# A change to a kernel

A Trainium2 kernel in raw Bass. Each change is traced through the code before it is run; then its result is given, and at the end why.

## The inputs

The reference program's inputs, by name, type and shape:

~~~text
x: float32 [8, 256, 512]
ctx_2048: float32 [8, 256, 512]
L0_xattn_ssm_kernel: float32 [32, 512]
L0_xattn_D: float32 [32]
L0_ffn_w1: float32 [2048, 512]
L0_ffn_b1: float32 [2048]
L0_ffn_w2: float32 [512, 2048]
L0_ffn_b2: float32 [512]
L1_xattn_context_lens: int32 [1]
L1_xattn_Wq: float32 [512, 512]
L1_xattn_bq: float32 [512]
L1_xattn_gq: float32 [512]
L1_xattn_Wk: float32 [512, 512]
L1_xattn_bk: float32 [512]
L1_xattn_gk: float32 [512]
L1_xattn_Wv: float32 [512, 512]
L1_xattn_bv: float32 [512]
L1_xattn_Wk_img: float32 [512, 512]
L1_xattn_bk_img: float32 [512]
L1_xattn_gk_img: float32 [512]
L1_xattn_Wv_img: float32 [512, 512]
L1_xattn_bv_img: float32 [512]
L1_xattn_Wo: float32 [512, 512]
L1_xattn_bo: float32 [512]
L1_ffn_wa: float32 [512, 16]
L1_ffn_rg: float32 [16, 512, 256]
L1_ffn_rgb: float32 [16, 256]
L1_ffn_rw1: float32 [16, 512, 256]
L1_ffn_rb1: float32 [16, 256]
L1_ffn_rw2: float32 [16, 256, 512]
L1_ffn_rb2: float32 [16, 512]
L1_ffn_sg: float32 [2, 512, 256]
L1_ffn_sgb: float32 [2, 256]
L1_ffn_sw1: float32 [2, 512, 256]
L1_ffn_sb1: float32 [2, 256]
L1_ffn_sw2: float32 [2, 256, 512]
L1_ffn_sb2: float32 [2, 512]
~~~

## The kernel

This version passes the check below. Parts that the changes do not touch are left out, as marked.

~~~python
from contextlib import ExitStack, contextmanager
import numpy as np
import concourse.bass as bass
from concourse import mybir
from concourse.alu_op_type import AluOpType as ALU
ACT = mybir.ActivationFunctionType
AX = mybir.AxisListType
F32 = mybir.dt.float32
BF16 = mybir.dt.bfloat16
I32 = mybir.dt.int32
U32 = mybir.dt.uint32
P = 128
B, S, D = 8, 256, 512
TOK = B * S
NT = TOK // P
# ... lines 16 to 29 left out
        self.engine, self.sem, self.start, self.n, self.i, self.per = engine, sem, 0, 0, None, 0
# ... lines 31 to 96 left out
        sem = k.semaphore
# ... lines 98 to 213 left out
        sem = k.semaphore
# ... lines 215 to 423 left out
        sem = k.semaphore
# ... lines 425 to 529 left out
        sem = lambda name: k.semaphore(("f_" + name))
# ... lines 531 to 856 left out
def stage_keys_values(k, ahead, qw, ow, vectors, ks, v_hi, v_lo, x_mean, x_rstd, qs, kb, k_hi, k_lo):
    nc = k.nc
    with ExitStack() as ctx:
# ... lines 860 to 877 left out
        sem = lambda name: k.semaphore(("k_" + name))
# ... lines 879 to 894 left out
        splits = lambda i: sum(1 if is_key(j) else TPB for j in range(1, i + 1))
        stores = lambda i: sum(KEY_INCS for j in range(i % 2, i + 1, 2) if is_key(j))
# ... lines 897 to 951 left out
        def _(act):
            def split_source(i):
# ... lines 954 to 958 left out
                else:
                    if batch(i):
                        act.wait_ge(k_psum, 2 * (ITEMS.index(("q", batch(i) - 1)) + 1))
# ... lines 962 to 1103 left out
        def _(pe):
# ... lines 1105 to 1138 left out
            def turn_x(b):
                for t in range(TPB):
                    pe.wait_ge(xn_ready, b * TPB + t + 1)
                    if b:
                        pe.wait_ge(c_low, splits(ITEMS.index(("q", b - 1)) - 1) + t + 1)
# ... lines 1144 to 1190 left out
        sem = lambda name: k.semaphore(("at_" + name))
        b_loaded, dve_step, maxes_zeroed, stat_done = (sem(n) for n in ("bl", "dve", "mz", "sd"))
        s_psum, max_read, maxes_ready, m_psum, maxT_ready, st_psum, exped, p_high, p_low, o_psum, o_read = (
            sem(n) for n in ("sp", "mr", "mx", "mp", "mt", "stp", "ex", "ph", "pl", "op", "od"))
# ... lines 1195 to 1474 left out
                pe.matmul(psP[1][:, 0:S], k.ones[:, :], diag[:, :, :].rearrange("p t q -> p (t q)"), start=True, stop=True)\
                  .then_inc(r_psum, 1)
            def turn_out(c):
                pe.wait_ge(o_read, (c + 1) * G)
                if c:
                    pe.wait_ge(y_added, c * TPB)
                if queried(c + 3):
                    pe.wait_ge(squared, (nth(c + 3) + 1) * 2 * DC)
                for t in range(TPB):
                    for d in range(DC):
                        last = pe.transpose(psP[t][:, d * P:(d + 1) * P], o[c % 2][:, t, d * P:(d + 1) * P], k.ident[:, :])
                    last.then_inc(ot_psum, 1)
            def project(c, t, h):
                if h == 0:
                    pe.wait_ge(ot_low, c * TPB + t + 1)
                    if c == 0:
                        pe.wait_ge(bias_low, 1)
                    if t and queried(c + 3):
                        pe.wait_ge(normed, (nth(c + 3) + 1) * DC)
                    pe.matmul(psP[t][:, :], ones_b[:, :], bo_parts[:, :], start=True, stop=False)
                for d in (2 * h, 2 * h + 1):
                    last = three_products(pe, psP[t][:, :], [a[:, d, t * P:(t + 1) * P] for a in (o_hi, o_lo)],
                                          [ow[:, s, d, :] for s in range(2)], False, d == DC - 1)
                if h:
                    last.then_inc(y_psum, 1)
            for b, u in STEPS:
                g = b * G + u
                if unit(g):
                    transposed_scores(g)
                if unit(g + 2):
                    scores(g + 2)
                if unit(g + 1):
                    turn_maxes(g + 1)
                if unit(g - 2):
                    values(g - 2)
                if u in (2, 3) and queried(b + 2):
                    turn_x(b, nth(b + 2), u - 2)
                for c in range(B):
                    if (b, u) == turn_step(c):
                        turn_out(c)
                    for t in range(TPB):
                        for h in range(2):
                            if (b, u) == project_step(c, t, h):
                                project(c, t, h)
                if u == 0 and queried(b + 1):
                    spread(b, nth(b + 1))
                if u == 4 and queried(b + 2):
                    q = nth(b + 2)
                    pe.wait_ge(x_low, q * TPB + 2)
                    query_highs(0, range(DC))
                    query_lows(0)
                    if b >= 2:
                        pe.wait_ge(y_added, (b - 1) * TPB)
                    elif q:
                        pe.wait_ge(normed, q * DC)
                    query_highs(1, range(2))
                if u == 5 and queried(b + 2):
                    query_highs(1, range(2, DC))
                    query_lows(1)
                    pe.wait_ge(squared, nth(b + 2) * 2 * DC + 2)
                    query_highs(2, range(DC))
                if u == 6 and queried(b + 2):
                    query_lows(2)
                    pe.wait_ge(squared, nth(b + 2) * 2 * DC + 4)
                    query_highs(3, range(DC))
                    query_lows(3)
                if u == 7 and queried(b + 2):
                    query_sums(g, nth(b + 2))
E_N = 16
SH_N = 2
FE = 256
F2 = FE // P
CHUNK = 256
ST = CHUNK // P
CH = TOK // CHUNK
BLK = 128
NBLK = (2 * TOK + E_N * (BLK - 1)) // BLK
FLOOR = 0.498
OWN_RAW = 3
LENT_RAW = 4
# ... lines 1555 to 1561 stand in the diff
EARLY = [CH - 2, CH - 1] + list(range(CH - 4))
# ... lines 1563 to 1569 stand in the diff
        sb = lambda name, shape, dt: ctx.enter_context(nc.sbuf_tensor(name, shape, dt))
        two = lambda name, shape, dt: [sb(f"{name}{i}", shape, dt) for i in range(2)]
        wa = sb("r_wa", [P, DC, E_N], F32)
        mean, var, tmp, rstd, gain, shift = (sb(f"r_{n}", [P, NT], F32) for n in ("mean", "var", "tmp", "rstd", "gain", "shift"))
        xn, xT = two("r_xn", [P, D], F32), two("r_xT", [P, DC, P], F32)
        rows = [sb(f"r_rows{i}", [P, 2, D], BF16) for i in range(SETS)]
        turned = [kept[q // ST][:, q % ST, :, :].rearrange("p s (c t) -> p s c t", c=DC) for q in range(SETS)]
        ex = sb("r_exp", [P, NT, E_N], F32)
        bias_raw = sb("r_braw", [P, D], F32)
        psX = [ctx.enter_context(nc.psum_tensor(f"ps_rx{i}", [P, D], F32)) for i in range(SETS)]
        psL = ctx.enter_context(nc.psum_tensor("ps_rl", [P, NT * E_N], F32))
        raw = [sb(f"r_raw{i}", [P, 1024], F32) for i in range(6)]
        w_loaded, w_high = [k.semaphore(f"r_w{i}") for i in range(6)], k.semaphore("r_whi")
        rows_high, rows_low = k.semaphore("r_rh"), k.semaphore("r_rl")
        dst = [(sgu, e, m) for e in range(SH_N) for m in range(2)] + [(sd, e, 0) for e in range(SH_N)]
        place = lambda n, s: (dst[n][0][:, s, dst[n][1], dst[n][2], :] if n < 4 else dst[n][0][:, s, dst[n][1], :])
        sem = lambda name: k.semaphore(("r_" + name))
        wa_loaded, dve_step, var_ready, rstd_ready, xn_ready, added, x_psum, xT_ready, x_high, x_low, logits, exped = (
            sem(n) for n in ("wa", "dve", "var", "rstd", "xn", "add", "xp", "xT", "xh", "xl", "log", "ex"))
        bias_zeroed, bias_loaded, bias_high, x_stored, scaled = (sem(n) for n in ("bz", "bl", "bh", "xst", "sca"))
        rows_stored, turned_stored = ([sem(f"{n}{i}") for i in range(SETS)] for n in ("rs", "ts"))
        block = ctx.enter_context(nc.Block())
        chunks = lambda a: a.rearrange("p (c t) -> p c t", c=DC)
        rows_dram = k.scratch["rows"].rearrange("(t p) d -> t p d", p=P)
        mid_dram = k.scratch["mid"].rearrange("(t p) d -> t p d", p=P)
        @block.sync
        def _(sp):
            sp.dma_start(wa[:, :, :], k.ins["L1_ffn_wa"].rearrange("(c p) e -> p c e", p=P)).then_inc(wa_loaded, 16)
            sp.wait_ge(bias_zeroed, 1)
            for at in (0, LO_AT, HI_AT):
                sp.dma_start(bias_raw[at:at + E_N, :], k.ins["L1_ffn_rb2"]).then_inc(bias_loaded, 16)
            for at in (0, LO_AT):
                sp.dma_start(bias_raw[at + E_N:at + E_N + SH_N, :], k.ins["L1_ffn_sb2"]).then_inc(bias_loaded, 16)
            for n in range(6):
                src = k.ins[("L1_ffn_sg", "L1_ffn_sw1")[dst[n][2]] if n < 4 else "L1_ffn_sw2"][dst[n][1], :, :]
                sp.dma_start(raw[n][:, :].rearrange("p (c n) -> p c n", c=D // P if n < 4 else F2),
                             src.rearrange("(c p) n -> p c n", p=P)).then_inc(w_loaded[n], 16)
            for t in range(NT):
                q = t % SETS
                sp.wait_ge(rows_low, t + 1)
                sp.dma_start(rows_dram[t, :, :], rows[q][:, :, :].rearrange("p s d -> p (s d)")).then_inc(rows_stored[q], 16)
                sp.wait_ge(x_low, t + 1)
                sp.dma_start(k.scratch["turned"][t, :, :], turned[q].rearrange("p s c t -> p (s c t)")).then_inc(turned_stored[q], 16)
                sp.wait_ge(added, t + 1)
                sp.dma_start(mid_dram[t, :, :], k.x[:, t, :]).then_inc(x_stored, 16)
            for q in range(SETS):
                sp.wait_ge(rows_stored[q], 16 * NT // SETS)
                sp.wait_ge(turned_stored[q], 16 * NT // SETS)
            sp.wait_ge(x_stored, 16 * NT)
        @block.gpsimd
        def _(pool):
            pool.memset(bias_raw[:, :], 0.0).then_inc(bias_zeroed, 1)
            pool.wait_ge(var_ready, 1)
            for tiles in (slice(0, FRONT), slice(FRONT, NT)):
                pool.tensor_tensor(rstd[:, tiles], var[:, tiles], k.pow_half[:, tiles], ALU.pow).then_inc(rstd_ready, 1)
            for n in range(6):
                pool.wait_ge(w_loaded[n], 16)
                pool.tensor_copy(place(n, 0), raw[n][:, :]).then_inc(w_high, 1)
            k.clear_retired(pool)
        @block.vector
        def _(dve):
            link = Link(dve, dve_step)
            mean_var(link, dve, stats, mean[:, :], var[:, :], tmp[:, :], LN_EPS)
            dve.sem_inc(var_ready, 1)
            def scales(n, tiles):
                dve.wait_ge(rstd_ready, n)
                dve.tensor_scalar(gain[:, tiles], rstd[:, tiles], 1.0, None, ALU.add).then_inc(scaled, 1)
                dve.scalar_tensor_tensor(shift[:, tiles], mean[:, tiles], -1.0, rstd[:, tiles], ALU.mult, ALU.mult).then_inc(scaled, 1)
            def normalise(t):
                if t >= 2:
                    dve.wait_ge(x_psum, t - 1)
                    dve.wait_ge(rows_low, t - 1)
                dve.tensor_scalar(xn[t % 2][:, :], k.x[:, t, :], mean[:, t:t + 1], rstd[:, t:t + 1], ALU.subtract, ALU.mult).then_inc(xn_ready, 1)
            def split(t):
                q = t % SETS
                dve.wait_ge(rows_high, t + 1)
                dve.tensor_tensor(rows[q][:, 1, :], xn[t % 2][:, :], rows[q][:, 0, :], ALU.subtract).then_inc(rows_low, 1)
                dve.wait_ge(x_high, t + 1)
                dve.tensor_tensor(turned[q][:, 1, :, :], chunks(psX[q][:, :]), turned[q][:, 0, :, :], ALU.subtract).then_inc(x_low, 1)
            def weight_lows(n):
# ... lines 1650 to 1680 left out
                    last = pe.matmul(psL[:, t * E_N:(t + 1) * E_N], xT[t % 2][:, c, :], wa[:, c, :], start=(c == 0), stop=(c == DC - 1))
                last.then_inc(logits, 1)
            pe.wait_ge(wa_loaded, 16)
            turn(0)
            turn(1)
            for t in range(NT):
                score(t)
                if t + 2 < NT:
                    turn(t + 2)
        @block.scalar
        def _(act):
            for t in range(NT):
                q = t % SETS
                act.wait_ge(xn_ready, t + 1)
                if t >= SETS:
                    act.wait_ge(rows_stored[q], 16 * (t // SETS))
                act.activation(rows[q][:, 0, :], xn[t % 2][:, :], ACT.Copy).then_inc(rows_high, 1)
                act.wait_ge(x_psum, t + 1)
                if t >= 2:
                    act.wait_ge(logits, t - 1)
                act.activation(xT[t % 2][:, :, :], chunks(psX[q][:, :]), ACT.Copy).then_inc(xT_ready, 1)
                if t >= SETS:
                    act.wait_ge(turned_stored[q], 16 * (t // SETS))
                act.activation(turned[q][:, 0, :, :], chunks(psX[q][:, :]), ACT.Copy).then_inc(x_high, 1)
                if t in (0, FRONT):
                    act.wait_ge(scaled, 2 if t == 0 else 4)
                act.activation(k.x[:, t, :], k.x[:, t, :], ACT.Identity, bias=shift[:, t:t + 1], scale=gain[:, t:t + 1]).then_inc(added, 1)
            act.wait_ge(logits, NT)
            act.activation(ex[:, :, :].rearrange("p t e -> p (t e)"), psL[:, :], ACT.Exp, scale=-1.0).then_inc(exped, 1)
            act.wait_ge(bias_loaded, 16 * 5)
            act.activation(down_bias[:, :], bias_raw[:, :], ACT.Copy).then_inc(bias_high, 1)
def stage_route_and_shared(k, xaff, sgu, sd, down_bias, xT, W, bias_rows, expert, token, target, weight, e_rows, e_yo, fetched, late_shares):
    nc = k.nc
    with ExitStack() as ctx:
        sb = lambda name, shape, dt: ctx.enter_context(nc.sbuf_tensor(name, shape, dt))
        two = lambda name, shape, dt: [sb(f"{name}{i}", shape, dt) for i in range(2)]
        spare = W[:, E_N - 2:E_N, :, :, :].rearrange("p e h c f -> p (e h c f)").bitcast(F32)
        taken = [0]
        def early(width, dt=F32):
            taken[0] += width
            a = spare[:, taken[0] - width:taken[0]]
            return a if dt is F32 else a.bitcast(dt)
        best = early(NT * 8).rearrange("p (t n) -> p t n", t=NT)
        index = early(NT * 8, U32).rearrange("p (t n) -> p t n", t=NT)
        indexf = early(NT * 8).rearrange("p (t n) -> p t n", t=NT)
        iota_e = sb("s_iota_e", [P, E_N], F32)
        table_of = lambda n=NT: early(n * E_N).rearrange("p (t e) -> p t e", e=E_N)
        shares = table_of()
        sharesT = sb("s_sharesT", [P, NT - 4, P], BF16)
        iota_j = sb("s_iota_j", [P, NBLK], F32)
        hot = [table_of() for i in range(2)]
        both = table_of()
        before = sb("s_before", [P, P], F32)
        pos = table_of()
        run = [table_of(NT + 1) for i in range(2)]
        blocks = [sb(f"s_blocks{i}", [P, E_N], F32) for i in range(2)]
        start = sb("s_start", [P, E_N], F32)
        slotf = sb("s_slotf", [P, 2, NT], F32)
        slots = sb("s_slots", [P, 2, NT], U32)
        entries = sb("s_entries", [P, 2, NT, 2], F32)
        table = sb("s_table", [NBLK, BLK, 2], F32)
        wf = two("s_wf", [P, NBLK], F32)
        targetf, wrap = sb("s_targetf", [P, NBLK], F32), sb("s_wrap", [P, NBLK], F32)
        total = sb("s_total", [P, NT], F32)
        warm = sb("s_warm", [P, 1], F32)
        x = sb("s_x", [P, ST, D], F32)
        gf = two("s_gf", [P, F2, CHUNK], F32)
        y_hi, y_lo = sb("s_yhi", [P, SH_N, F2, CHUNK], BF16), sb("s_ylo", [P, SH_N, F2, CHUNK], BF16)
        own_raw = [sb(f"s_raw{i}", [P, DC, FE], F32)[:, :, :] for i in range(OWN_RAW)]
        lent = W[:, E_N - 4:E_N, :, :, :].rearrange("p e h c f -> p (e h c f)").bitcast(F32)
        lent_raw = [lent[:, i * DC * FE:(i + 1) * DC * FE].rearrange("p (c f) -> p c f", c=DC) for i in range(2 * LENT_RAW)]
        LENT_END, SPARE_END = 2 * (E_N - 4), 2 * (E_N - 2)
        def place_of(n):
            if n < LENT_END:
                return n % RAW_N
            if n < SPARE_END:
                return RAW_N + n - LENT_END
            return (n - SPARE_END) % OWN_RAW
        def raw_at(n):
            place = place_of(n)
# ... lines 1761 to 1766 stand in the diff
        psR = ctx.enter_context(nc.psum_tensor("ps_sr", [P, 2, NT * E_N], F32))
        psG = [ctx.enter_context(nc.psum_tensor(f"ps_sg{i}", [P, F2, CHUNK], F32)) for i in range(2)]
        psU = [ctx.enter_context(nc.psum_tensor(f"ps_su{i}", [P, F2, CHUNK], F32)) for i in range(2)]
        psD = [ctx.enter_context(nc.psum_tensor(f"ps_sd{i}", [P, D], F32)) for i in range(ST)]
        psTab = ctx.enter_context(nc.psum_tensor("ps_stab", [P, 2, NBLK], F32))
        sem = lambda name: k.semaphore(("s_" + name))
        consts, both_ready, counted, dve_step, slots_ready, scattered = (sem(n) for n in ("co", "bo", "ct", "dve", "sl", "sc"))
        gu_psum, gelu_done, y_full, y_high, y_low, d_psum, d_added = (
            sem(n) for n in ("gu", "ge", "yf", "yh", "yl", "dp", "da"))
# ... lines 1776 to 1781 stand in the diff
        turned_dram = k.scratch["turned"].rearrange("(i s) p d -> i p s d", s=ST)
        mid_dram = k.scratch["mid"].rearrange("(t p) d -> t p d", p=P)
        table_dram = k.scratch["slots"]
        W_half = lambda n, h: W[:, n // 2, h, :, n % 2 * FE:(n % 2 + 1) * FE]
        rows_loaded, x_stored, late_loaded = fetched
        x_tile = lambda i, s: (x[:, s, :], e_yo[s], e_rows[s].bitcast(F32))[X_PLACE[i]]
        x_uses = lambda i: [n for n in range(i + 1) if X_PLACE[n] == X_PLACE[i]]
        experts_of = lambda i: range(FIRST_E[i], FIRST_E[i + 1])
        shares_of = lambda tile: late_shares[0:K_ROWS, tile - ST * LATE[0], :] if tile // ST in LATE else (
            sharesT[0:K_ROWS, tile if tile < ST * LATE[0] else tile - 2 * ST, :])
        turned_shares = lambda h: psD[h][:, :].bitcast(BF16).rearrange("p (t q) -> p t q", t=NT // 2)
        @block.sync
# ... lines 1794 to 1800 stand in the diff
                src = k.ins[("L1_ffn_rg", "L1_ffn_rw1")[n % 2]][n // 2, :, :].rearrange("(p c) f -> p c f", c=DC)
                sp.dma_start(raw_at(n), src).then_inc(raw_loaded[place_of(n)], 16)
            def load_x(i, s):
                if len(x_uses(i)) > 1:
                    sp.wait_ge(x_stored[s], 16 * (x_uses(i)[-2] + 1))
                sp.dma_start(x_tile(i, s), mid_dram[EARLY[i] * ST + s, :, :]).then_inc(x_loaded[X_PLACE[i]][s], 16)
            def store_x(i, s):
                sp.wait_ge(d_added, i * ST + s + 1)
                if i:
                    sp.wait_ge(x_stored[s], 16 * i)
                sp.dma_start(mid_dram[EARLY[i] * ST + s, :, :], x_tile(i, s)).then_inc(x_stored[s], 16)
            for n in range(RAW_N):
                load_raw(n)
            sp.wait_ge(table_set, 2)
            sp.dma_start(table_dram.rearrange("(j p) w -> j p w", p=BLK), table[:, :, :]).then_inc(table_stored, 16)
            sp.dma_start(bias_rows[0:E_N, 0:FE], k.ins["L1_ffn_rgb"]).then_inc(rows_got, 16)
            sp.dma_start(bias_rows[0:E_N, FE:], k.ins["L1_ffn_rb1"]).then_inc(rows_got, 16)
            for i in range(3):
                for s in range(ST):
                    load_x(i, s)
# ... lines 1821 to 1835 stand in the diff
            for s in range(ST):
                store_x(CN - 2, s)
            sp.wait_ge(gu_psum, (CN - 1) * SH_N)
            sp.dma_start(xT[0][:, :, :, :].rearrange("p s h d -> p s (h d)"), turned_dram[LATE[0], :, :, :]).then_inc(late_loaded, 16)
            for s in range(ST):
                sp.wait_ge(x_stored[s], 16 * (CN - 1))
            for s in range(ST):
                store_x(CN - 1, s)
            sp.wait_ge(rows_got, 32)
        @block.gpsimd
        def _(pool):
            pool.iota(iota_e[:, :], [[1, E_N]], base=0, channel_multiplier=0, allow_small_or_imprecise_dtypes=True).then_inc(consts, 1)
            pool.iota(iota_j[:, :], [[1, NBLK]], base=0, channel_multiplier=0, allow_small_or_imprecise_dtypes=True).then_inc(consts, 1)
            for s in range(2):
                pool.iota(entries[:, s, :, 0], [[P, NT]], base=s * TOK, channel_multiplier=1,
                          allow_small_or_imprecise_dtypes=True).then_inc(consts, 1)
            pool.affine_select(out=before[:, :], in_=k.ones[:, :], compare_op=ALU.is_gt, fill=0.0, base=0,
                               pattern=[[1, P]], channel_multiplier=-1).then_inc(consts, 1)
            pool.iota(table[:, :, 0], [[1, BLK]], base=2 * TOK, channel_multiplier=BLK,
                      allow_small_or_imprecise_dtypes=True).then_inc(table_set, 1)
            pool.memset(table[:, :, 1], 0.0).then_inc(table_set, 1)
            pool.memset(cols[:, :, :], 0.0).then_inc(cols_set, 1)
            pool.wait_ge(cols_set, 1)
            for at in (E_N, LO_AT + E_N):
                pool.memset(cols[:, :, at:at + SH_N], 1.0).then_inc(cols_set, 1)
            def gate_lows(e):
                pool.wait_ge(raw_high, 2 * e + 1)
                pool.tensor_tensor(W_half(2 * e, 1), raw_at(2 * e), W_half(2 * e, 0), ALU.subtract).then_inc(gate_low, 1)
            def scatter(n):
# ... lines 1865 to 1883 stand in the diff
        @block.vector
        def _(dve):
            link = Link(dve, dve_step)
            def gate(i, e):
                dve.wait_ge(gelu_done, i * SH_N + (e + 1))
                for f in range(F2):
                    last = dve.scalar_tensor_tensor(gf[e][:, f, :], psU[e][:, f, :],
                                                    k.vectors[:, ROWS["sb1"] + 2 * e + f:ROWS["sb1"] + 2 * e + f + 1],
                                                    gf[e][:, f, :], ALU.add, ALU.mult)
                last.then_inc(y_full, 1)
            def low_part(i, e):
                dve.wait_ge(y_high, i * SH_N + (e + 1))
                dve.tensor_tensor(y_lo[:, e, :, :], gf[e][:, :, :], y_hi[:, e, :, :], ALU.subtract).then_inc(y_low, 1)
            def hidden(i, e):
# ... lines 1898 to 1903 stand in the diff
            def add_sums(i):
                for s in range(ST):
                    dve.wait_ge(d_psum, i * ST + (s + 1))
                    dve.wait_ge(x_loaded[X_PLACE[i]][s], 16 * len(x_uses(i)))
                    dve.tensor_tensor(x_tile(i, s), x_tile(i, s), psD[s][:, :], ALU.add).then_inc(d_added, 1)
            for t in range(NT):
                link(dve.max(best[:, t, :], xaff[:, t, :]), wait=False)
            dve.wait_ge(dve_step, NT)
            for t in range(NT):
                link(dve.max_index(index[:, t, :], best[:, t, :], xaff[:, t, :]), wait=False)
            dve.wait_ge(dve_step, 2 * NT)
            link(dve.tensor_copy(indexf[:, :, :], index[:, :, :]))
            dve.wait_ge(consts, 5)
            for s in range(2):
                link(dve.tensor_tensor(hot[s][:, :, :], iota_e[:, :].unsqueeze(1).broadcast_to([P, NT, E_N]),
                                       indexf[:, :, s:s + 1].broadcast_to([P, NT, E_N]), ALU.is_equal))
            dve.tensor_tensor(both[:, :, :], hot[0][:, :, :], hot[1][:, :, :], ALU.add).then_inc(both_ready, 1)
            link(dve.tensor_tensor(total[:, :], best[:, :, 0], best[:, :, 1], ALU.add))
            link(dve.reciprocal(total[:, :], total[:, :]))
            for s in range(2):
                link(dve.tensor_tensor(entries[:, s, :, 1], best[:, :, s], total[:, :], ALU.mult))
            spread = lambda n: entries[:, n, :, 1].unsqueeze(2).broadcast_to([P, NT, E_N])
            link(dve.tensor_tensor(shares[:, :, :], hot[0][:, :, :], spread(0), ALU.mult), wait=False)
            link(dve.tensor_tensor(pos[:, :, :], hot[1][:, :, :], spread(1), ALU.mult))
            link(dve.tensor_tensor(shares[:, :, :], shares[:, :, :], pos[:, :, :], ALU.add))
            dve.wait_ge(cols_set, 3)
            link(dve.tensor_copy(cols[:, :, 0:E_N], shares[:, :, :]))
            link(dve.tensor_copy(cols[:, :, LO_AT:LO_AT + E_N], cols[:, :, 0:E_N]), wait=False)
            dve.tensor_tensor(cols[:, :, HI_AT:HI_AT + E_N], shares[:, :, :], cols[:, :, 0:E_N], ALU.subtract).then_inc(cols_ready, 1)
            dve.wait_ge(dve_step, link.at())
            hidden(0, 0)
            dve.wait_ge(counted, 1)
            link(dve.memset(run[0][:, 0:1, :], 0.0))
            link(dve.tensor_copy(run[0][:, 1:, :], psR[:, 1, :].rearrange("p (t e) -> p t e", e=E_N)))
            a, step = 0, 1
            while step <= NT:
                link(dve.tensor_tensor(run[1 - a][:, step:, :], run[a][:, step:, :], run[a][:, 0:NT + 1 - step, :], ALU.add))
                link(dve.tensor_copy(run[1 - a][:, 0:step, :], run[a][:, 0:step, :]))
                a, step = 1 - a, 2 * step
            link(dve.tensor_scalar(blocks[0][:, :], run[a][:, NT, :], 1.0 / BLK, (BLK - 1.0) / BLK - FLOOR, ALU.mult, ALU.add))
            link(dve.tensor_scalar(blocks[0][:, :], blocks[0][:, :], ROUND, ROUND, ALU.add, ALU.subtract))
            link(dve.tensor_copy(start[:, :], blocks[0][:, :]))
            hidden(0, 1)
            b, step = 0, 1
            while step < E_N:
                link(dve.tensor_tensor(blocks[1 - b][:, step:], blocks[b][:, step:], blocks[b][:, 0:E_N - step], ALU.add))
                link(dve.tensor_copy(blocks[1 - b][:, 0:step], blocks[b][:, 0:step]))
                b, step = 1 - b, 2 * step
            link(dve.tensor_tensor(start[:, :], blocks[b][:, :], start[:, :], ALU.subtract))
            link(dve.tensor_tensor(pos[:, :, :], psR[:, 0, :].rearrange("p (t e) -> p t e", e=E_N), run[a][:, 0:NT, :], ALU.add))
            link(dve.tensor_scalar(blocks[b][:, :], start[:, :], float(BLK), None, ALU.mult))
            link(dve.tensor_tensor(pos[:, :, :], pos[:, :, :], blocks[b][:, :].unsqueeze(1).broadcast_to([P, NT, E_N]), ALU.add))
            for s in range(2):
# ... lines 1957 to 1964 stand in the diff
                link(dve.tensor_copy(weight[:, :], psTab[:, 1, :]), wait=False)
                link(dve.tensor_copy(target[:, :], targetf[:, :]), wait=False)
                link(dve.tensor_scalar(wrap[:, :], targetf[:, :], float(TOK), float(TOK), ALU.is_ge, ALU.mult))
                link(dve.tensor_tensor(targetf[:, :], targetf[:, :], wrap[:, :], ALU.subtract))
                link(dve.tensor_scalar(targetf[:, :], targetf[:, :], float(TOK - 1), None, ALU.min))
                dve.tensor_copy(token[:, :], targetf[:, :]).then_inc(token_ready, 1)
            for i in range(1, CN):
                gate(i, 0)
                if i > 1:
                    for e in experts_of(i - 1)[1:]:
                        up_lows(e)
                low_part(i, 0)
                add_sums(i - 1)
                if i == CN - 1:
                    block_tables()
                gate(i, 1)
                up_lows(FIRST_E[i])
                low_part(i, 1)
                if i == 1:
                    link(dve.memset(wf[0][:, :], -1.0))
                    for e in range(E_N):
                        link(dve.scalar_tensor_tensor(wf[1 - e % 2][:, :], iota_j[:, :], start[:, e:e + 1], wf[e % 2][:, :],
                                                      ALU.is_ge, ALU.add))
                    link(dve.tensor_copy(expert[:, :], wf[0][:, :]))
            for e in experts_of(CN - 1)[1:]:
                up_lows(e)
            add_sums(CN - 1)
        @block.scalar
        def _(act):
            def load_xT(i):
                act.dma_start(xT[i % 2][:, :, :, :].rearrange("p s h d -> p s (h d)"), turned_dram[EARLY[i], :, :, :]).then_inc(xT_loaded[i % 2], 16)
            def keep_shares():
                act.wait_ge(cols_turned, 2)
                act.activation(sharesT[0:K_ROWS, 0:NT // 2, :], turned_shares(0)[0:K_ROWS, :, :], ACT.Copy).then_inc(shares_ready, 1)
                act.activation(late_shares[0:K_ROWS, :, :], turned_shares(1)[0:K_ROWS, 0:2 * ST, :], ACT.Copy).then_inc(shares_ready, 1)
                act.activation(sharesT[0:K_ROWS, NT // 2:, :], turned_shares(1)[0:K_ROWS, 2 * ST:, :], ACT.Copy).then_inc(shares_ready, 1)
            act.activation(warm[:, :], k.small[:, 2:3], ACT.Gelu)
# ... lines 2002 to 2008 stand in the diff
                quarter = lambda n: halves[len(halves) * n // 4:len(halves) * (n + 1) // 4]
                for e in range(SH_N):
                    act.wait_ge(gu_psum, i * SH_N + (e + 1))
                    if i:
                        act.wait_ge(y_low, (i - 1) * SH_N + (e + 1))
                    for f in range(F2):
                        last = act.activation(gf[e][:, f, :], psG[e][:, f, :], ACT.Gelu,
                                              bias=k.vectors[:, ROWS["sgb"] + 2 * e + f:ROWS["sgb"] + 2 * e + f + 1])
                    last.then_inc(gelu_done, 1)
                    if e == SH_N - 1 and i + 2 < CN:
                        load_xT(i + 2)
                    for n in quarter(2 * e):
                        raw_highs(n)
                    if i == 0 and e == 1:
                        keep_shares()
                    act.wait_ge(y_full, i * SH_N + (e + 1))
                    if i:
                        act.wait_ge(d_psum, i * ST)
                    act.activation(y_hi[:, e, :, :], gf[e][:, :, :], ACT.Copy).then_inc(y_high, 1)
                    for n in quarter(2 * e + 1):
                        raw_highs(n)
        @block.tensor
        def _(pe):
            def up(i, p, e):
                for ps, m in ((psG, 0), (psU, 1)):
                    if m and i == CN - 1 and e == SH_N - 1:
                        turn_table()
                    for f in range(F2):
                        for c in range(DC):
                            col = c * FE + f * P
                            last = three_products(pe, ps[e][:, f, :], [sgu[:, s, e, m, col:col + P] for s in range(2)],
                                                  [xT[p][:, :, h, c * P:(c + 1) * P] for h in range(2)], c == 0, c == DC - 1)
                last.then_inc(gu_psum, 1)
            def down(i):
                for s in range(ST):
                    if i:
                        pe.wait_ge(d_added, i * ST + (s - 1))
                    else:
                        pe.wait_ge(shares_ready, 3)
                    pe.matmul(psD[s][:, :], shares_of(EARLY[i] * ST + s), down_bias[0:K_ROWS, :], start=True, stop=False)
                for e in range(SH_N):
                    pe.wait_ge(y_low, i * SH_N + (e + 1))
                    for s in range(ST):
                        for f in range(F2):
                            last = three_products(pe, psD[s][:, :], [a[:, e, f, s * P:(s + 1) * P] for a in (y_hi, y_lo)],
                                                  [sd[:, h, e, f * D:(f + 1) * D] for h in range(2)],
                                                  False, e == SH_N - 1 and f == F2 - 1)
                        if e == SH_N - 1:
                            last.then_inc(d_psum, 1)
            def turn_shares():
                pe.wait_ge(cols_ready, 1)
                for t in range(NT):
                    last = pe.transpose(turned_shares(t // (NT // 2))[0:K_ROWS, t % (NT // 2), :], cols[:, t, :], k.ident_b[:, :])
                    if t % (NT // 2) == NT // 2 - 1:
                        last.then_inc(cols_turned, 1)
            def turn_table():
                pe.wait_ge(table_loaded, 16)
                for w in range(2):
                    last = pe.transpose(psTab[:, w, :], table[:, :, w], k.ident[0:NBLK, 0:NBLK])
                last.then_inc(table_turned, 1)
            up(0, 0, 0)
            pe.wait_ge(both_ready, 1)
            flat = both[:, :, :].rearrange("p t e -> p (t e)")
            pe.matmul(psR[:, 0, :], before[:, :], flat, start=True, stop=True)
            pe.matmul(psR[:, 1, :], k.ones[:, :], flat, start=True, stop=True).then_inc(counted, 1)
            up(0, 0, 1)
            turn_shares()
            for i in range(1, CN):
                if i >= 2:
                    pe.wait_ge(xT_loaded[i % 2], 16 * (i // 2))
                pe.wait_ge(y_full, i * SH_N - 1)
                up(i, i % 2, 0)
                down(i - 1)
                pe.wait_ge(y_full, i * SH_N)
                up(i, i % 2, 1)
            down(CN - 1)
def stage_experts(k, out, sgu, sd, down_bias, shares, late_xT, late_loaded, W, bias_rows, expert, token, target, weight, rows, yo, fetched, stored):
    nc = k.nc
    with ExitStack() as ctx:
        sb = lambda name, shape, dt: ctx.enter_context(nc.sbuf_tensor(name, shape, dt))
# ... lines 2089 to 2101 left out
        sem = lambda name: k.semaphore(("e_" + name))
        rows_loaded, x_stored, _ = fetched
# ... lines 2104 to 2147 left out
        def _(sp):
# ... lines 2149 to 2153 left out
            for i in range(2):
                sp.wait_ge(x_stored[i], 16 * CN)
# ... lines 2156 to 2170 left out
        def _(act):
            def out_rows(j):
# ... lines 2173 to 2175 left out
                else:
                    act.wait_ge(x_stored[j], 16 * CN)
# ... lines 2178 to 2393 left out
def build(nc, ins, out, scratch):
    with ExitStack() as ctx:
# ... lines 2396 to 2434 left out
        with ExitStack() as moe:
# ... lines 2436 to 2445 left out
            lasting = lambda name: moe.enter_context(nc.semaphore(name))
            rows_loaded, x_stored, stored = ([lasting(f"e_{n}{i}") for i in range(2)] for n in ("rl", "xs", "st"))
            fetched = (rows_loaded, x_stored, lasting("e_late"))
            with ExitStack() as routed:
                with ExitStack() as shared:
# ... lines 2451 to 2456 left out
                    W = routed.enter_context(nc.sbuf_tensor("expert_weights", [P, E_N, 2, DC, 2 * FE], BF16, side="right"))
# ... lines 2458 to 2491 left out
~~~

## The check

Each version is built for the chip and then run in the instruction-level simulator with its race detector on. The run must end, and the outputs must be finite and agree with the reference within bounds. A version can fail by a data race, a semaphore race, a deadlock, NaN or inf, wrong values, a read of memory that it has not written, or a refusal by the build. The simulator fills memory that was never written with NaN and refuses most reads of bytes that still belong to an earlier tile.

## Change 1, to the kernel above

~~~diff
--- before.py
+++ after.py
@@ -1555,7 +1555,7 @@
 RAW_N = OWN_RAW + LENT_RAW
 SETS = 4
 LO_AT = 32
-X_PLACE = (0, 1, 2, 0, 2, 1)
+X_PLACE = (0, 1, 2, 2, 0, 1)
 HI_AT = 64
 FRONT = 4
 K_ROWS = 96
@@ -1563,7 +1563,8 @@
 LATE = [CH - 4, CH - 3]
 CN = len(EARLY)
 LOADS = [range(7, 10), range(10, 14), range(14, 20), range(20, 26), range(26, 30), range(30, 32)]
-FIRST_E = [i * E_N // CN for i in range(CN + 1)]
+FIRST_E = [0, 3, 5, 8, 11, 13, 16]
+VECTOR_GATES = (3, 5, 7, 9)
 def stage_router(k, stats, xaff, sgu, sd, down_bias, kept):
     nc = k.nc
     with ExitStack() as ctx:
@@ -1761,6 +1762,13 @@
             return own_raw[place] if place < OWN_RAW else lent_raw[place - OWN_RAW]
         def occupant(n):
             return max((m for m in range(n) if place_of(m) == place_of(n)), default=None)
+        def low_made(n):
+            e = n // 2
+            if n % 2:
+                return up_low, e + 1
+            if e in VECTOR_GATES:
+                return vector_gate_low, VECTOR_GATES.index(e) + 1
+            return gate_low, sum(1 for m in range(e + 1) if m not in VECTOR_GATES)
         def turns_at(n):
             return sum(1 for m in range(n + 1) if place_of(m) == place_of(n))
         cols = early(NT * K_ROWS // 2, BF16).rearrange("p (t c) -> p t c", t=NT)
@@ -1776,6 +1784,7 @@
         table_set, table_stored, table_loaded, table_turned = (sem(n) for n in ("tse", "tst", "tl", "tt"))
         cols_set, cols_ready, cols_turned, shares_ready, token_ready, rows_got = (sem(n) for n in ("cs", "cr", "ctn", "shr", "tok", "brow"))
         raw_loaded, raw_high, gate_low, up_low = [sem(f"rl{i}") for i in range(RAW_N + LENT_RAW)], sem("rh"), sem("gl"), sem("ul")
+        vector_gate_low = sem("vgl")
         xT_loaded = [sem(f"xtl{i}") for i in range(2)]
         x_loaded = [[sem(f"xl{i}{s}") for s in range(ST)] for i in range(max(X_PLACE) + 1)]
         block = ctx.enter_context(nc.Block())
@@ -1794,7 +1803,7 @@
         def _(sp):
             def load_raw(n):
                 if occupant(n) is not None:
-                    sp.wait_ge((gate_low, up_low)[occupant(n) % 2], occupant(n) // 2 + 1)
+                    sp.wait_ge(*low_made(occupant(n)))
                 if n == LENT_END:
                     sp.wait_ge(slots_ready, 1)
                     sp.wait_ge(cols_turned, 2)
@@ -1821,15 +1830,15 @@
             for i in range(CN):
                 if i in (3, 5):
                     for s in range(ST):
-                        load_x(i, s)
+                        load_x({3: 4, 5: 5}[i], s)
                 for n in LOADS[i]:
                     load_raw(n)
                     if n == LOADS[i][0] and i >= 2:
                         for s in range(ST):
                             store_x(i - 2, s)
-                if i == 4:
-                    for s in range(ST):
-                        load_x(i, s)
+                        if i == 4:
+                            for s in range(ST):
+                                load_x(3, s)
                 if i == CN - 2:
                     sp.wait_ge(scattered, 16 * 2 * NT)
                     sp.dma_start(table[:, :, :], table_dram.rearrange("(j p) w -> j p w", p=BLK)).then_inc(table_loaded, 16)
@@ -1865,19 +1874,19 @@
                 s, t = n // NT, n % NT
                 pool.indirect_dma_start(out=table_dram, out_offset=bass.IndirectOffsetOnAxis(ap=slots[:, s, t:t + 1], axis=0),
                                         in_=entries[:, s, t, :], in_offset=None).then_inc(scattered, 16)
-            gate_lows(0)
-            gate_lows(1)
+            for e in range(3):
+                gate_lows(e)
             pool.wait_ge(table_stored, 16)
             pool.wait_ge(slots_ready, 1)
-            for e in range(2, E_N):
-                for n in range((e - 2) * 4, min((e - 1) * 4, 2 * NT)):
+            for e in range(3, E_N):
+                for n in range((e - 3) * 4, min((e - 2) * 4, 2 * NT)):
                     scatter(n)
-                if e < E_N - 1:
+                if e < E_N - 1 and e not in VECTOR_GATES:
                     gate_lows(e)
             pool.wait_ge(scattered, 16 * 2 * NT)
             pool.wait_ge(token_ready, 1)
             for j in range(2):
-                pool.wait_ge(x_stored[j], 16 * (CN - 1))
+                pool.wait_ge(x_stored[j], 16 * (CN - 2))
                 pool.indirect_dma_start(out=e_rows[j], out_offset=None, in_=k.scratch["rows"],
                                         in_offset=bass.IndirectOffsetOnAxis(ap=token[:, j:j + 1], axis=0)).then_inc(rows_loaded[j], 16)
             gate_lows(E_N - 1)
@@ -1898,6 +1907,9 @@
                 gate(i, e)
                 low_part(i, e)
             def up_lows(e):
+                if e in VECTOR_GATES:
+                    dve.wait_ge(raw_high, 2 * e + 1)
+                    dve.tensor_tensor(W_half(2 * e, 1), raw_at(2 * e), W_half(2 * e, 0), ALU.subtract).then_inc(vector_gate_low, 1)
                 dve.wait_ge(raw_high, 2 * e + 2)
                 dve.tensor_tensor(W_half(2 * e + 1, 1), raw_at(2 * e + 1), W_half(2 * e + 1, 0), ALU.subtract)\
                    .then_inc(up_low, 1)
@@ -1957,8 +1969,8 @@
                 link(dve.tensor_tensor(both[:, :, :], pos[:, :, :], hot[s][:, :, :], ALU.mult))
                 link(dve.tensor_reduce(slotf[:, s, :], both[:, :, :], AX.X, ALU.add))
             dve.tensor_copy(slots[:, :, :], slotf[:, :, :]).then_inc(slots_ready, 1)
-            up_lows(0)
-            up_lows(1)
+            for e in experts_of(0):
+                up_lows(e)
             def block_tables():
                 dve.wait_ge(table_turned, 1)
                 link(dve.tensor_copy(targetf[:, :], psTab[:, 0, :]))
@@ -2002,7 +2014,7 @@
             def raw_highs(n):
                 act.wait_ge(raw_loaded[place_of(n)], 16 * turns_at(n))
                 for m in (n - 4, n - 3) if n >= SPARE_END else range(LENT_END - RAW_N, LENT_END - OWN_RAW) if n == LENT_END else ():
-                    act.wait_ge((gate_low, up_low)[m % 2], m // 2 + 1)
+                    act.wait_ge(*low_made(m))
                 act.activation(W_half(n, 0), raw_at(n), ACT.Copy).then_inc(raw_high, 1)
             for i in range(CN):
                 halves = range(2 * FIRST_E[i], 2 * FIRST_E[i + 1])
~~~

### Trace

1. The hunks in diff order.
   - `X_PLACE` becomes (0,1,2,2,0,1). This touches `x`, `e_rows` and `x_loaded`.
   - `FIRST_E` becomes [0,3,5,8,11,13,16] (it was [0,2,5,8,10,13,16]), and `VECTOR_GATES` = (3,5,7,9) is new.
   - `low_made(n)` names the semaphore and count for a low half.
   - `vector_gate_low` is a new semaphore.
   - `load_raw` and `raw_highs` wait through `low_made`.
   - The sync loop loads x chunk 4 at i=3, chunk 3 at i=4 and chunk 5 at i=5.
   - Pool makes gates 0 to 2 first, shifts its scatters and skips the vector gates. Its gather waits for `x_stored` at 16*(CN-2).
   - `up_lows` makes the gate low for vector gates, and DVE runs `experts_of(0)` before its loop.

2. Constants: CH=8, EARLY=[6,7,0,1,2,3], CN=6, LATE=[4,5], RAW_N=7, LENT_END=24, SPARE_END=28. Places are n%7 below 24, then 7..10 for 24..27, then 0,1,2,0 for 28..31. Occupants are n-7 for 7..23, none for 24..27, then 21,22,23,28.

3. Do the `low_made` counts match the producers? Pool makes 0,1,2, then 4,6,8,10,11,12,13,14, then 15. For e=4, `sum(1 for m in range(e + 1) if m not in VECTOR_GATES)` gives 4; e=8 gives 6, e=14 gives 11, and each is that gate's position. DVE calls `up_lows` for 0,1,2 | 3 | 4,5 | 6,7,8 | 9,10,11 | 12,13 | 14,15, all ascending, so `up_low` reaches e+1 and `vector_gate_low` reaches index+1. Each semaphore has a single producing engine, so no wait can be met by the wrong increment.

4. Scatters: `range((e - 3) * 4, min((e - 2) * 4, 2 * NT))` for e=3..10 covers 0..31 once each; from e=11 it is empty. `wait_ge(scattered, 16 * 2 * NT)` can be met.

5. Is x place 2 (`e_rows`) safe? Chunks 2 and 3 use it. `load_x(3, s)` follows `store_x(2, s)` on sync and waits for `x_stored[s]` at 16*(2+1)=48. `store_x` chains on 16*i, so 48 means the store of chunk 2 has landed in full. The Trainium skill on DMA says only the full increment means all data has landed, and that two in-flight DMAs on one semaphore can mix counts; the chain leaves one store in flight per s. Place 0: `load_x(4)` waits 16, chunk 0 stored. Place 1: `load_x(5)` waits 32, chunk 1 stored. `x_loaded` waits are 16 for first uses and 32 for second.

6. Is the gather into `e_rows` early? It waits for 64, meaning chunks 0..3 are stored. Chunks 4 and 5 sit in `x` and `e_yo`, so `e_rows` has no later user here. `store_x(4)` cannot increment until 64 is reached. Chunk 4 in the stage-local `x` is closed by sync's `wait_ge(x_stored[s], 16 * (CN - 1))`. Chunk 5 in `e_yo` is closed by the waits at 16*CN in `stage_experts`.

7. Deadlock before the loop: Act i=0 has halves 0..5, quarters [0],[1,2],[3],[4,5], all from the first seven loads. Pool's `gate_lows(2)` needs raw_high 5, which follows `y_full` 2 from `hidden(0, 1)`. That DVE code needs `counted`, `consts` and `cols_set`; the last two are issued by Pool before `gate_lows(0)`. DVE's `up_lows(2)` needs raw_high 6, and Act produces it once `y_full` 2 is there. `slots_ready` is issued before these lows, so Pool proceeds. No cycle.

8. i=1: Act has halves 6..9, and loads 7,8,9 need gate_low 1, up_low 1 and gate_low 2. DVE reaches `up_lows(3)` after `gate(1, 1)`; it needs raw_high 7 and 8, and Act issues raws 6 and 7 before the second gelu. Load 13 then waits vector_gate_low 1, load 14 up_low 4. `store_x(0)` needs `add_sums(0)`, earlier in that DVE trip. Load 15 needs gate_low 4, and Pool meets it with raw_high 9.

9. i=2: quarters [10],[11,12],[13],[14,15]; every load was released in step 8. Load 16 waits up_low 5 and load 17 vector_gate_low 2 (both DVE i=2), load 18 up_low 6, load 19 gate_low 5 (raw_high 13).

10. i=3: quarters [16],[17,18],[19],[20,21]. DVE after `gate(3, 0)` runs `up_lows(6)` and `up_lows(7)`, which need raw_high up to 16, complete at the end of Act's trip 2. Load 20 then has up_low 7 and load 21 vector_gate_low 3, while Act reaches raws 20 and 21 only afterwards. `up_lows(8)` needs raw_high 18, from Act's first half of the trip.

11. i=4, the tight one: raw 24 is in quarter 2 and waits for the lows of 17..20: up_low 9, vector_gate_low 4, up_low 10, gate_low 7. DVE makes 9 and 10 after `gate(4, 0)`, before `gate(4, 1)`; their raw_highs reach at most 22, complete after Act's trip 3. Pool's e=10 needs raw_high 21. So Act cannot stall DVE in a ring. `add_sums(3)` needs `load_x(3)`, which follows load 26 (no occupant) and `store_x(2)`; `add_sums(2)` ran at DVE i=3. The preceding loads 22 and 23 need up_low 8 and gate_low 6, and 24, 25 have no occupant. So chunk 3 arrives although its load is later than before.

12. i=5: quarters [26],[27,28],[29],[30,31]. Load 28 needs up_low 11 and load 29 gate_low 8; then the table load follows, so `turn_table` can run. Raw 28 needs gate_low 9 and up_low 13; DVE gives the latter after `gate(5, 0)`. `add_sums(4)` has chunk 4 loaded since i=3. Raw 29 needs gate_low 10, which has raw_high 27. Raw 30 needs up_low 14, after `gate(5, 1)` and `block_tables`. Load 31 needs gate_low 11 with raw_high 29, in Pool's loop and ahead of Pool's `token_ready` wait. Pool's 64 comes from `store_x(3)`, issued before load 31. No ring.

13. Is the new DVE subtract sound? It reads `raw_at(2 * e)` and `W_half(2 * e, 0)` after raw_high 2e+1, and the place is reloaded only after `low_made`. Operands are SBUF tiles over all partitions with the same dtypes as the up low beside it. The four experts are below 12, so W regions lent as staging are not written. W 12 to 15 overwrites stay guarded: raw 24 waits for lows of 17..20, raws from 28 for n-4 and n-3.

14. Remaining: no memory is added, one semaphore is added; the allocator is left out, and a single name is a small risk. `max(X_PLACE) + 1` stays 3. The spare tables are still overwritten only after `slots_ready` and `cols_turned`.

15. Weighing: no unordered access, miscount or ring was found. The riskiest new access is the earlier gather into `e_rows`, closed by the chained `x_stored` wait at 64 together with chunk 4 living in place 0. The forecast is a pass.

Verdict before the run: it passes the check (chance of passing: 91 in 100).

### Result

The version passed the check. It also gave the right result on a Trainium2 chip.

## Why change 1 passed

A near version deadlocked:

~~~text
DeadlockException: Deadlock detected!
simulate(): machine quiescent with 43 timeline(s) still parked — deadlock:
  core 0 I-11496: parked on SemWait { wait: SyncWait { sync_type: semaphore, id: 103, ant_name: Some("s_ul"), wait_mode: sem_ge_imm, wait_value: Some(11), wait_reg: None }, receive_overhead_ns: 0 }
  core 0 I-11666: parked on SemWait { wait: SyncWait { sync_type: semaphore, id: 105, ant_name: Some("s_rh"), wait_mode: sem_ge_imm, wait_value: Some(27), wait_reg: None }, receive_overhead_ns: 35 }
[cut]
~~~

From that version to this one:

~~~diff
--- before.py
+++ after.py
@@ -1837,7 +1837,7 @@
                         for s in range(ST):
                             store_x(i - 2, s)
-                if i == 4:
-                    for s in range(ST):
-                        load_x(3, s)
+                        if i == 4:
+                            for s in range(ST):
+                                load_x(3, s)
                 if i == CN - 2:
                     sp.wait_ge(scattered, 16 * 2 * NT)
@@ -1970,6 +1970,6 @@
                 link(dve.tensor_reduce(slotf[:, s, :], both[:, :, :], AX.X, ALU.add))
             dve.tensor_copy(slots[:, :, :], slotf[:, :, :]).then_inc(slots_ready, 1)
-            up_lows(0)
-            up_lows(1)
+            for e in experts_of(0):
+                up_lows(e)
             def block_tables():
                 dve.wait_ge(table_turned, 1)
~~~

Two places decide it: expert 2's low half and where `load_x(3, s)` sits. `FIRST_E` starts 0, 3, and the DVE loop skips `experts_of(0)[1:]` because of `if i > 1`. Only `for e in experts_of(0): up_lows(e)` makes `up_lows(2)`.

The near version called `up_lows(0)` and `up_lows(1)` alone, so `up_low` ran one short: 10 after expert 10, 11 only after expert 11.

Its message shows `s_ul` awaited at 11. By the printed code only `load_raw(28)` (occupant 21, expert 10) waits for that, so I-11496 is likely sync. Expert 11's low follows `add_sums(3)`, which needs chunk 3; there `load_x(3, s)` came after loads 26 to 29. Sync waits for DVE, and DVE for sync. `s_rh` at 27 fits Pool in `gate_lows(13)`: Act made 25 highs, then waited for the second gate of trip 4.

Here `up_lows(10)` gives 11 before `add_sums(3)`, and chunk 3 is loaded right after load 26 and `store_x(2, s)`. Either hunk alone breaks this ring (not run), but the load order alone leaves another: raw 28 waits for `up_low` 13, which would then need `up_lows(13)` behind `gate(5, 1)`, and Act reaches that gate's gelu only after raw 28. Without `up_lows(2)`, `W_half(5, 1)` would still lack its subtraction.

The rule comes from the code: a counted wait holds only if every earlier producer runs, and a load must not queue behind a wait that needs it.

The trace in hindsight. The forecast was right. Step 3 decided it: the DVE order 0,1,2 | 3 | 4,5 | 6,7,8 | 9,10,11 | 12,13 | 14,15 gives `up_low` e+1 at every expert. Step 11 closed the other half, with `load_x(3)` behind load 26, which has no occupant. Step 12 named `up_low` 11 for load 28 without setting it against `add_sums(3)`, the ring the near version met. Step 15 ranked the gather into `e_rows` riskiest; the near run points to the counts and the load order instead. Step 14 rested on the left-out allocator; the run settles the semaphore doubt. The pass also settles the doubts about rings in steps 7 to 12.

To carry over. When a change regroups work over loop trips, list every producer call by trip, the group before the loop included, and compare the running count with each counted wait. Then check that no load on the same queue sits behind a wait whose producer needs that load.
